# A change to a kernel

A Trainium2 kernel in raw Bass. Each change is traced through the code before it is run; then its result is given, and at the end why.

## The inputs

From the reference program:

~~~python
kernel_name = 'mk_vit_tower_d1_tok_img1024_r4_3bfeac'
~~~

The reference program's inputs, by name, type and shape:

~~~text
x: float32 [16, 4, 128, 256]
L0_tok_w1: float32 [32, 128]
L0_tok_b1: float32 [32]
L0_tok_w2: float32 [512, 32]
L0_tok_b2: float32 [512]
L0_attn_W_qkv: float32 [768, 256]
L0_attn_b_qkv: float32 [768]
L0_attn_W_o: float32 [256, 256]
L0_attn_b_o: float32 [256]
L0_ffn_gate_w: float32 [64, 256]
L0_ffn_gate_bias: float32 [64]
L0_ffn_eg_w: float32 [64, 128, 256]
L0_ffn_eu_w: float32 [64, 128, 256]
L0_ffn_ed_w: float32 [64, 256, 128]
L0_ffn_sg_w: float32 [256, 256]
L0_ffn_su_w: float32 [256, 256]
L0_ffn_sd_w: float32 [256, 256]
~~~

## The kernel

This version passes the check below. Parts that the changes do not touch are left out, as marked.

~~~python
import concourse.bass as bass
from concourse import mybir
from contextlib import ExitStack
F32 = mybir.dt.float32
BF16 = mybir.dt.bfloat16
I32 = mybir.dt.int32
ALU = mybir.AluOpType
ACT = mybir.ActivationFunctionType
AX = mybir.AxisListType.X
SP, PE, POOL = mybir.EngineType.SP, mybir.EngineType.PE, mybir.EngineType.Pool
SCALAR, VECTOR = mybir.EngineType.Activation, mybir.EngineType.DVE
P = 128
NB = 16
NG = 4
D = 256
KT = D // P
TOKENS = NB * P
# ... lines 18 to 21 left out
E, INTER, TOPK = 64, 128, 6
EG, TOPG = 8, 4
EPS = 1e-5
BIG = 3.0e38
# ... lines 26 to 29 left out
W_AT, TO_AT = D, D + 1
# ... lines 31 to 38 left out
NY = 4
NFIN = 6
NROW = 4
# ... lines 42 to 46 left out
C_AT = {}
for _name, _n in (("ident", P), ("tri", P), ("tri_t", P), ("pick", GH), ("before", P), ("half", 2), ("term", 3), ("ebase", E),
                  ("dest", NB * TOPK), ("spill", 1 + NY), ("upto", E), ("tile", NTAB)):
    C_AT[_name] = (_at, _n)
    _at += _n
C_COLS = _at
def wait(eng, sem, n):
    if not isinstance(n, int) or n > 0:
        eng.wait_ge(sem, n)
def build(nc, x, w1t, b1, w2t, b2, wqkv, bqkv, wo, bo, gate, gbias, sgu, sd, wexp, const, out):
    ds = bass.ds
    slots_dram = nc.dram_tensor("slot_rows", (SLOTS + DEAD * P, ROW), F32, kind="Internal").ap()
    y_dram = nc.dram_tensor("y_rows", (TOKENS * TOPK + NY * P, D), F32, kind="Internal").ap()
    with ExitStack() as ctx:
# ... lines 61 to 66 left out
        const_sb = sb("const_sb", [P, C_COLS])
        def c(name, rows=P):
            at, n = C_AT[name]
# ... lines 70 to 91 left out
        gate_sb = sb("gate_sb", [P, KT, E])
# ... lines 93 to 103 left out
        h_all = sb("h_all", [P, NB, D])
        st = sb("st", [P, 2, 6])
        mv = sb("mv", [P, 2, 2])
        rs = sb("rs", [P, 2, 2])
# ... lines 108 to 110 left out
        mrs = sb("mrs", [P, 2, 2])
# ... lines 112 to 120 left out
        shift_t = sb("shift_t", [P, P], BF16)
# ... lines 122 to 124 left out
        o_sb = sb("o_sb", [P, D])
        ont = sb("ont", [P, KT, P])
# ... lines 127 to 134 left out
        top8 = sb("top8", [P, 9])
        topr = sb("topr", [P, E + 2])
        tsum = sb("tsum", [P, 1])
        tinv = sb("tinv", [P, 2])
        sel_b = sb("sel_b", [P, 2, E], BF16)
        selsum = sb("selsum", [P, E + 1], BF16)
        key = sb("key", [P, E])
        key8 = sb("key8", [P, 8])
# ... lines 143 to 158 left out
        more_turns = sb("more_turns", [1, 1], I32)
# ... lines 160 to 163 left out
        early_rows = xring[:].rearrange("p (i k) n -> p i k n", k=TOPK)
        def row_of(img):
            n = img % NROW
            return row[:, n, :, :] if n < NROW - 2 else early_rows[:, n - NROW + 2, :, :]
# ... lines 168 to 170 left out
        x2t_all = x_sb[:].rearrange("p b g d -> p (b g) d")
        at = NB * D
        sth = flat[:, at:at + 2 * 2 * D].rearrange("p (m n) -> p m n", m=2)
        at += 2 * 2 * D
        sht = flat[:, at:at + 4 * 2 * D].rearrange("p (t m n) -> p t m n", t=2, m=2)
        at += 4 * 2 * D
        fin_sb = flat[:, at:at + NFIN * TOPK * D].rearrange("p (i k n) -> p i k n", k=TOPK, n=D)
# ... lines 178 to 181 left out
        psQ, psO, psA, psX, psC = ps[0:4], ps[4], ps[5], ps[6], ps[7]
# ... lines 183 to 185 left out
        def S(name):
            if name not in s:
                s[name] = sem(name)
            return s[name]
        weights_in = {name: S(f"{name}_in") for name in ("w1", "b1", "w2", "b2", "wqkv", "bqkv", "wo", "bo", "gbias",
                                                         "gate", "sgu", "sd")}
        const_in = S("const_in")
        x_in = [S(f"x_in{i}") for i in range(7)]
        for name in ("consts_ready", "sum_act", "sum_dve", "tok_chain", "tok_hid", "tok_tanh",
                     "tok_h", "bv_spread", "bv_projected", "bias_joined", "tok_w", "tok_shift", "tok_exp",
# ... lines 196 to 202 stand in the diff
                     "tab_ready", "xt_done", "xt_ready",
                     "up_done", "silu_done", "h_ready", "h_turned", "ht_ready", "down_done", "pads_zero", "pads_ready", "y_ready",
                     "fin_half", "fin_pair", "fin_ready"):
            S(name)
        scattered = [S(f"scattered{i}") for i in range(NROW)]
        padded = S("padded")
        w_in = [S(f"w_in{q}") for q in range(U)]
        xt_in = [S(f"xt_in{q}") for q in range(U)]
        y_out = [S(f"y_out{a}") for a in range(NY)]
        stored = S("stored")
        fin_in = [S(f"fin_in{j}") for j in range(NFIN)]
# ... lines 214 to 217 left out
        PARTS = ((0, 1), (1, 4), (4, 8), (8, 12), (12, NB))
        PART_AT = {0: 2, 3: 3, 7: 4}
        ACT_SUMS = {-3: (0, 1, 2), -1: (4, 5), 0: (8,), 1: (9,), 2: (10, 11), 3: (12,), 4: (13,), 5: (14,), 6: (15,)}
        DVE_SUMS = {-3: (3,), -1: (6, 7)}
        def part_at(part):
            bank, col = ((psA, 0), (psX, 0), (psC, 0), (psC, E), (psC, E))[part]
# ... lines 224 to 227 left out
        def has(b, lo=0, hi=NB - 1):
            return not isinstance(b, int) or lo <= b <= hi
# ... lines 230 to 252 left out
        def _(sp):
            def load_image(j):
                sp.dma_start(x_sb[:, j, :, :], x[j].rearrange("g c d -> c g d")).then_inc(x_in[j], 16)
            load_image(0)
            sp.dma_start(w1_sb[:], w1t).then_inc(weights_in["w1"], 16)
            sp.dma_start(b1_sb[:], b1).then_inc(weights_in["b1"], 16)
            sp.dma_start(w2_sb[:], w2t).then_inc(weights_in["w2"], 16)
            sp.dma_start(b2_sb[:], b2).then_inc(weights_in["b2"], 16)
            load_image(1)
            sp.dma_start(const_sb[:], const).then_inc(const_in, 16)
            load_image(2)
            load_image(3)
            sp.dma_start(wqkv_sb[:], wqkv).then_inc(weights_in["wqkv"], 16)
            sp.dma_start(bqkv_sb[:], bqkv).then_inc(weights_in["bqkv"], 16)
            sp.dma_start(wo_sb[:], wo).then_inc(weights_in["wo"], 16)
            sp.dma_start(bo_sb[:], bo.to_broadcast([P, D])).then_inc(weights_in["bo"], 16)
            for j in range(1, 4):
                sp.dma_start(x_sb[:, 4 * j:4 * j + 4, :, :].rearrange("p b g d -> p (b g) d"),
                             x[4 * j:4 * j + 4].rearrange("b g c d -> c (b g) d")).then_inc(x_in[3 + j], 16)
            sp.dma_start(gbias_sb[:], gbias.to_broadcast([P, E])).then_inc(weights_in["gbias"], 16)
            sp.dma_start(gate_sb[:], gate).then_inc(weights_in["gate"], 16)
            sp.dma_start(sgu_sb[:], sgu).then_inc(weights_in["sgu"], 16)
            sp.dma_start(sd_sb[:], sd).then_inc(weights_in["sd"], 16)
            sp.wait_ge(S("pads_ready"), 1)
            sp.dma_start(slots_dram[0:SLOTS, :].rearrange("(e r) n -> r e n", e=E)[0:P],
                         pads[:, 0:1, :].to_broadcast([P, E, ROW])).then_inc(padded, 16)
            for k in range(0, DEAD, NY):
                sp.dma_start(slots_dram[SLOTS + k * P:SLOTS + (k + NY) * P, :].rearrange("(a r) n -> r a n", a=NY),
                             pads[:, 1:1 + NY, :]).then_inc(padded, 16)
            sp.wait_ge(padded, 16 + 16 * (DEAD // NY))
            for n in range(NROW):
                sp.wait_ge(scattered[n], 16 * TOPK * NB // NROW)
            sp.wait_ge(S("tab_ready"), TABLES)
            def load_tile(t):
                u, uq = t + 1, (t + 1) % U
                at, slot, ex, fresh = loaded(tab_i[0:1, ds(u, 1), :].rearrange("p a b -> p (a b)"), SP,
                                             (SLOTS + (DEAD - 1) * P, RING - 1, E - 1, 1))
                wait(sp, S("down_done"), u - RING + 1)
                sp.dma_start(wring[:, ds(slot, 1), :], wexp[ds(ex, 1)].rearrange("a p d -> p a d"),
# ... lines 292 to 308 stand in the diff
            nc.gpsimd.memset(pads[:], 0.0).then_inc(S("pads_zero"), 1)
            pool.wait_ge(S("pads_zero"), 1)
            nc.gpsimd.tensor_copy(pads[:, :, TO_AT:TO_AT + 1].rearrange("p a o -> p (a o)").bitcast(I32),
                                  c("spill").bitcast(I32)).then_inc(S("pads_ready"), 1)
            def roots(lo, hi, n, to):
                nc.gpsimd.tensor_tensor(rs[:, to, lo:hi], rv[:, lo:hi], minus_half[:, lo:hi], ALU.pow).then_inc(
                    S("rooted"), 1)
                pool.wait_ge(S("rooted"), n)
                nc.gpsimd.tensor_tensor(mrs[:, to, lo:hi], nm[:, lo:hi], rs[:, to, lo:hi], ALU.mult).then_inc(
                    S("root_ready"), 1)
            nc.gpsimd.memset(minus_half[:], -0.5).then_inc(S("half_set"), 1)
            pool.wait_ge(S("half_set"), 1)
            for n in range(2):
                pool.wait_ge(S("var_ready"), 2 * n + 2)
                roots(n, n + 1, n + 1, 1)
            pool.wait_ge(S("bias_joined"), 1)
            def split(ins, n):
                ins.then_inc(S("bias_split"), 1)
                pool.wait_ge(S("bias_split"), n)
# ... lines 328 to 336 left out
            nc.gpsimd.tensor_tensor(bo_rows[:], bo_term[:, 0, :], bo_term[:, 2, :], ALU.add).then_inc(
                S("bias_rows"), 1)
            def step(b, par):
                e = b - 3
                def scatter(choices):
                    for k in choices:
                        nc.gpsimd.indirect_dma_start(
                            out=slots_dram,
                            out_offset=bass.IndirectOffsetOnAxis(ap=slot_ix[:, e % NROW, k:k + 1], axis=0),
# ... lines 346 to 359 stand in the diff
            image_loop(pool, step, -2, NB + 2)
            pool.wait_ge(S("tab_ready"), TABLES)
            def scatter_tile(t):
                q, a = t % U, t % NY
                pool.wait_ge(S("y_ready"), t + 1)
                wait(pool, y_out[a], 16 * (t // NY))
                pool.sem_inc(S("pool_step"), 1)
                nc.gpsimd.indirect_dma_start(
                    out=y_dram,
                    out_offset=bass.IndirectOffsetOnAxis(ap=xring[:, q, TO_AT:TO_AT + 1].bitcast(I32), axis=0),
                    in_=y[:, a, :], in_offset=None, bounds_check=TOKENS * TOPK + NY * P - 1,
# ... lines 371 to 373 left out
        def _(act):
            summed = [0]
            def sum_image(b):
                act.wait_ge(x_in[min(b, 3 + b // 4)], 16)
                if summed[0]:
                    act.wait_ge(S("sum_act"), summed[0])
                summed[0] += 1
                nc.scalar.activation(junk, x_sb[:, b, :, :].rearrange("p g d -> p (g d)"), ACT.Identity,
                                     accum_out=xsum[:, b:b + 1]).then_inc(S("sum_act"), 1)
            def mixing_tanh(part):
                lo, hi = PARTS[part]
                act.wait_ge(S("tok_hid"), 2 * part + 1)
                nc.scalar.activation(gel[:, 3, lo:hi], gel[:, 2, lo:hi], ACT.Tanh, scale=0.7978845608028654).then_inc(
                    S("tok_tanh"), 1)
            def mixing_exp(part):
                lo, hi = PARTS[part]
                act.wait_ge(S("tok_shift"), part + 1)
                nc.scalar.activation(wexpd[:, lo:hi, :], wshift[:, lo:hi, :], ACT.Exp).then_inc(S("tok_exp"), 1)
            sum_image(0)
            mixing_tanh(0)
            sum_image(1)
            mixing_exp(0)
            sum_image(2)
            def shared_silu(j):
                for m in range(2):
                    act.wait_ge(S("gu_done"), 4 * j + m + 1)
                    wait(act, S("sh_chain"), 2 * (j - 1) + m + 1)
                    nc.scalar.activation(sth[:, m, :], psG[m][:], ACT.Silu).then_inc(S("gu_silu"), 1)
            def step(b, par):
                a, v, cc, d, q = b + 2, b + 1, b - 1, b - 2, 1 - par
                if b == 1:
                    mixing_exp(2)
                def exp(g):
                    act.wait_ge(S("keyed_done"), b + 1)
                    wait(act, S("pv_done"), NGRP * (b - 1) + g + 1)
                    nc.scalar.activation(probt[:, g].rearrange("p a k -> p (a k)"), psQ[g][:], ACT.Exp).then_inc(
                        S("exp_done"), 1)
                def keys(m):
                    for half in range(2):
                        last = nc.scalar.activation(kpair[:, par, m, half, :], psA[:, (2 + m) * P:(3 + m) * P],
                                                    ACT.Identity, bias=bk_half[:, m, half:half + 1],
                                                    scale=c("half")[:, half:half + 1])
                    last.then_inc(S("k_ready"), 1)
# ... lines 417 to 454 stand in the diff
                if has(d):
# ... lines 456 to 465 stand in the diff
                    if b == -2:
                        act.wait_ge(S("qk_bias"), 2)
# ... lines 468 to 481 stand in the diff
                    shared_silu(0)
            image_loop(act, step, -2, NB + 1)
            act.wait_ge(S("tab_ready"), TABLES)
            nc.scalar.activation(silu[:, 0, :], silu[:, 1, :], ACT.Silu)
            def turned(v):
                act.wait_ge(S("h_turned"), v + 1)
                wait(act, S("down_done"), v - 1)
                nc.scalar.copy(ht[:, v % 2, :], ps[4 + v % 2][:, 0:P]).then_inc(S("ht_ready"), 1)
            def tile_step(t):
                u = t + 1
                act.wait_ge(S("xt_done"), u + 1)
                wait(act, S("up_done"), u - 1)
                nc.scalar.copy(xt[:, u % 2].rearrange("p a k -> p (a k)"), psT[u % 2][:, 0:D]).then_inc(
                    S("xt_ready"), 1)
                if t >= 0:
                    act.wait_ge(S("up_done"), t + 1)
                    wait(act, S("h_ready"), t - 1)
# ... lines 499 to 505 left out
            for b in range(NB):
                act.wait_ge(S("fin_ready"), b + 1)
                act.dma_start(out[b * P:(b + 1) * P, :], h_all[:, b, :]).then_inc(stored, 16)
            act.wait_ge(stored, 16 * NB)
        @block.vector
        def _(dve):
# ... lines 512 to 531 left out
            def sum_image(b):
                dve.wait_ge(x_in[min(b, 3 + b // 4)], 16)
                nc.vector.reduce_sum(xsum[:, b:b + 1], x_sb[:, b, :, :].rearrange("p g d -> p (g d)"),
                                     axis=AX).then_inc(S("sum_dve"), 1)
            def lk(ins):
                link(ins, "tok_chain", 0, tok)
            def hidden(part):
                lo, hi = PARTS[part]
                at = part_at(part)[0]
# ... lines 541 to 546 left out
                nc.vector.tensor_tensor(g[2], g[0], g[1], ALU.mult).then_inc(S("tok_hid"), 1)
# ... lines 548 to 553 left out
                nc.vector.tensor_copy(before_b[:], c("before"))
                nc.vector.tensor_copy(base_b[:], c("ebase"))
                nc.vector.tensor_copy(upto_b[:], c("upto", E)).then_inc(S("consts_ready"), 1)
            def gelu(part):
# ... lines 558 to 560 left out
                nc.vector.scalar_tensor_tensor(out=g[4], in0=g[3], scalar=1.0, in1=g[0],
                                               op0=ALU.add, op1=ALU.mult).then_inc(S("tok_hid"), 1)
            def shift(part):
                lo, hi = PARTS[part]
                n, at = hi - lo, part_at(part)[1]
# ... lines 566 to 571 left out
                nc.vector.tensor_tensor(wshift[:, lo:hi, :], wtok[:, lo:hi, :],
                                        wsm[:, 0, lo:hi].unsqueeze(2).to_broadcast([P, n, NG]),
                                        ALU.subtract).then_inc(S("tok_shift"), 1)
# ... lines 575 to 587 left out
            def image(t, img):
                return t[:, ds(img, 1), :].rearrange("p a d -> p (a d)")
            def mix(a, g):
                hb = image(h_all, a)
                xg = x_sb[:, ds(a, 1), g, :].rearrange("p a d -> p (a d)")
                wg = wtok[:, ds(a, 1), g:g + 1].rearrange("p a d -> p (a d)")
# ... lines 594 to 600 left out
            def apply(src, dst, which):
                return nc.vector.tensor_scalar(dst, src, mv[:, which, 0:1], rs[:, 1, which:which + 1],
                                               ALU.subtract, ALU.mult)
            def terms(lo, hi):
                nc.vector.tensor_scalar(rv[:, lo:hi], mv[:, lo:hi, 1], EPS, None, ALU.add).then_inc(S("var_ready"), 1)
                nc.vector.tensor_scalar(nm[:, lo:hi], mv[:, lo:hi, 0], -1.0, None, ALU.mult).then_inc(
                    S("var_ready"), 1)
            def nmax_of(b, half):
                dve.wait_ge(S("scores_done"), b + 1)
                two = slice(2 * half, 2 * half + 2)
                nc.vector.tensor_reduce(nmax[:, two, :], ps_low[:, two, :].rearrange("p g (a k) -> p g a k", a=GH),
                                        axis=AX, op=ALU.max, negate=True).then_inc(S("shift_parts"), 1)
            def shift_of(b, part):
                dve.wait_ge(S("shift_parts"), 3 * b + 2 + part)
                if part == 0:
                    wait(dve, S("shift_turned"), b)
# ... lines 617 to 620 left out
            o3 = psX[:].rearrange("p (h d) -> p h d", d=2 * HD)
            def den_of(cc):
                dve.wait_ge(S("ot_turned"), cc + 1)
                nc.vector.reciprocal(rden[:], o3[:, :, HD:HD + 1].rearrange("p h o -> p (h o)")).then_inc(
                    S("c2_chain"), 1)
            def normalise(cc):
                dve.wait_ge(S("c2_chain"), cc + 1)
                wait(dve, S("o_transposed"), cc)
                nc.vector.tensor_tensor(o_sb[:].rearrange("p (h d) -> p h d", d=HD), o3[:, :, 0:HD],
# ... lines 630 to 635 stand in the diff
                    dve.wait_ge(S("gate_tanh"), d + 1)
                    nc.vector.scalar_tensor_tensor(out=score[:], in0=gth[:], scalar=0.5, in1=gbias_half[:],
                                                   op0=ALU.mult, op1=ALU.add).then_inc(S("score_read"), 1)
                    return
# ... lines 640 to 646 stand in the diff
                if k == 1:
                    done(nc.vector.tensor_reduce(gmx[:, 0:EG], score[:].rearrange("p (g e) -> p g e", g=EG),
                                                 axis=AX, op=ALU.max))
                elif k == 2:
                    done(nc.vector.max(gmx8[:], gmx[:]))
                elif k == 3:
                    done(nc.vector.match_replace(gmr[:], gmx8[:], gmx[:], -BIG))
                elif k == 4:
                    done(nc.vector.tensor_scalar(gsel[:], gmr[:, 0:EG], -BIG, None, ALU.is_equal))
                elif k == 5:
                    done(nc.vector.tensor_tensor(mk[:, 0:E].rearrange("p (g e) -> p g e", g=EG),
                                                 score[:].rearrange("p (g e) -> p g e", g=EG),
                                                 gsel[:].unsqueeze(2).to_broadcast([P, EG, EG]), ALU.mult))
# ... lines 660 to 685 stand in the diff
                    dve.wait_ge(S("key_read"), d + 1)
                    nc.vector.max(key8[:], key[:]).then_inc(S("d_chain"), 1)
                elif k == 2:
# ... lines 689 to 694 stand in the diff
                elif k == 4:
                    dve.wait_ge(S("d_chain"), 2)
                    nc.vector.tensor_tensor(wjunk[:], wjunk[:], masked[:, q, 0:E].unsqueeze(1).to_broadcast([P, TOPK, E]),
                                            ALU.mult).then_inc(S("d_chain"), 1)
                elif k == 5:
                    dve.wait_ge(S("d_chain"), 3)
                    nc.vector.reduce_sum(wraw[:], wjunk[:], axis=AX).then_inc(S("d_chain"), 1)
                elif k == 6:
                    dve.wait_ge(S("d_chain"), 4)
                    nc.vector.tensor_scalar(row_of(d)[:, :, W_AT:W_AT + 1].rearrange("p k o -> p (k o)"), wraw[:],
                                            tinv[:, q:q + 1], None, ALU.mult).then_inc(S("row_ready"), 1)
            def shared_mul(j):
                for m in range(2):
                    dve.wait_ge(S("gu_silu"), 2 * j + m + 1)
                    dve.wait_ge(S("gu_done"), 4 * j + 3 + m)
                    wait(dve, S("shared_done"), 4 * (j - 1))
                    nc.vector.tensor_tensor(sht[:, j % 2, m, :], sth[:, m, :], psU[m][:], ALU.mult).then_inc(
                        S("sh_chain"), 1)
            def shared_out(j):
                for n in range(4):
                    hb = h_all[:, 4 * j + n, :]
                    dve.wait_ge(S("shared_done"), 4 * j + n + 1)
                    nc.vector.tensor_tensor(hb, hb, psD[n % 2][:, 0:D], ALU.add).then_inc(S("h2_ready"), 1)
            def step(b, par):
                a, v, cc, d, e, q = b + 3, b + 1, b - 1, b - 2, b - 3, 1 - par
# ... lines 720 to 724 left out
                lo, hi = 0 if has(a) else 1, 2 if has(cc) else 1
                ln = [0]
                def norm_step(ins):
                    ins.then_inc(S("ln_chain"), 1)
                    ln[0] += 1
                def aggregate():
                    at = ln[0]
                    dve.wait_ge(S("root_ready"), b + 3)
                    for w in range(lo, hi):
                        dve.wait_ge(S("ln_chain"), at)
                        norm_step(nc.vector.bn_aggr(mv[:, w, :], st[:, w, :]))
                def root_terms():
                    dve.wait_ge(S("ln_chain"), ln[0])
                    terms(lo, hi)
                def placed(k):
                    if has(e):
                        place(e, q, k)
                def routed(k):
                    if has(d):
                        route(d, par, k)
# ... lines 745 to 755 stand in the diff
                        hidden(PART_AT[b])
                    if b - 1 in PART_AT:
                        shift(PART_AT[b - 1])
                if has(cc):
                    normalise(cc)
                if has(b):
                    nmax_of(b, 1)
# ... lines 763 to 800 stand in the diff
                routed(7)
                if hi > lo:
                    root_terms()
                for k in range(8, ROUTE):
                    routed(k)
                if b in PART_AT:
                    gelu(PART_AT[b])
                if b > 1 and b - 1 in PART_AT:
                    weights(PART_AT[b - 1])
            def first_norm(n):
# ... lines 811 to 814 left out
                nc.vector.bn_stats(st[:, n, :], image(h_all, n)).then_inc(S("ln_chain"), 1)
                dve.wait_ge(S("ln_chain"), n + 1)
                nc.vector.bn_aggr(mv[:, n, :], st[:, n, :]).then_inc(S("first_stats"), 1)
                dve.wait_ge(S("first_stats"), n + 1)
                terms(n, n + 1)
            def first_apply(n):
                dve.wait_ge(S("root_ready"), n + 1)
                apply(image(h_all, n), xn[:, n, :], n).then_inc(S("ln1_done"), 1)
            first_norm(0)
            for img in DVE_SUMS[-3]:
                sum_image(img)
# ... lines 826 to 829 left out
            nc.vector.tensor_tensor(bk_half[:], bqkv_sb[:, 2:4].unsqueeze(2).to_broadcast([P, 2, 2]),
                                    c("half").unsqueeze(1).to_broadcast([P, 2, 2]), ALU.mult).then_inc(S("qk_bias"), 1)
            gelu(1)
            nc.vector.tensor_copy(bv_wide[:], bqkv_sb[:, 4:6].unsqueeze(2).to_broadcast([P, KT, P])).then_inc(
# ... lines 834 to 840 left out
            nc.vector.tensor_tensor(bo_sb[:], bo_sb[:], psC[:, 0:D], ALU.add).then_inc(S("bias_joined"), 1)
# ... lines 842 to 880 left out
            def weigh(v):
                a = v % NY
                dve.wait_ge(S("down_done"), v + 1)
                wait(dve, y_out[a], 16 * (v // NY))
                nc.vector.tensor_scalar(y[:, a, :], ps[6 + v % 2][:, 0:D], xring[:, v % U, W_AT:W_AT + 1], None,
                                        ALU.mult).then_inc(S("y_ready"), 1)
            def tile_step(t):
                dve.wait_ge(xt_in[t % U], 16 * (t // U) + 16)
                dve.wait_ge(S("silu_done"), t + 1)
                wait(dve, S("h_turned"), t - 1)
# ... lines 891 to 898 left out
            for b in range(NB + 2):
                if b in MUL_AT:
                    shared_mul(MUL_AT[b])
                if b < NB:
                    f = fin_sb[:, b % NFIN, :, :]
                    dve.wait_ge(fin_in[b % NFIN], 16 * (b // NFIN) + 16)
                    nc.vector.tensor_tensor(f[:, 0:3, :], f[:, 0:3, :], f[:, 3:6, :], ALU.add).then_inc(
                        S("fin_half"), 1)
                if b >= 2:
                    f = fin_sb[:, (b - 2) % NFIN, :, :]
                    dve.wait_ge(S("fin_pair"), 2 * (b - 2) + 2)
                    nc.vector.tensor_tensor(h_all[:, b - 2, :], f[:, 0, :], f[:, 2, :], ALU.add).then_inc(
# ... lines 911 to 923 left out
        def _(pe):
            def mm(*a, **k):
                return nc.tensor.matmul(*a, **k)
            def both(dst, lhs, rhs):
                for k in range(KT):
                    last = mm(dst, lhs(k), rhs(k), start=k == 0, stop=k == KT - 1)
                return last
            def mixing_in(part):
                lo, hi = PARTS[part]
                at = part_at(part)[0]
                pe.wait_ge(weights_in["w1"], 16)
                for name, sums in (("sum_act", ACT_SUMS), ("sum_dve", DVE_SUMS)):
                    pe.wait_ge(S(name), sum(img < hi for part_of in sums.values() for img in part_of))
                mm(at, w1_sb[:], xsum[:, lo:hi], start=True, stop=True).then_inc(S("tok_h"), 1)
            def mixing_out(part):
                lo, hi = PARTS[part]
                n, at = hi - lo, part_at(part)[1]
                pe.wait_ge(weights_in["w2"], 16)
                pe.wait_ge(S("tok_hid"), 2 * part + 2)
# ... lines 943 to 949 left out
            def shared_up(j, m):
                pe.wait_ge(S("x2t_ready"), 4 * j + 4)
# ... lines 952 to 954 left out
            def shared_down(j):
                pe.wait_ge(S("sh_chain"), 2 * j + 2)
                for n in range(4):
                    wait(pe, S("h2_ready"), 4 * j + n - 1)
# ... lines 959 to 965 left out
            def step(b, par):
                a, v, cc, d, e, q = b + 2, b + 1, b - 1, b - 2, b - 3, 1 - par
# ... lines 968 to 972 left out
                def scores():
                    pe.wait_ge(S("k_ready"), 2 * b + 2)
                    pe.wait_ge(S("q_ready"), 2 * b + 2)
                    wait(pe, S("exp_done"), NGRP * b)
                    for m in range(2):
                        for g in range(NGRP):
                            at = 32 * g
# ... lines 980 to 982 left out
                    for r in range(4):
                        for g in range(NGRP):
                            at, n = 32 * g, P - 32 * r
# ... lines 986 to 990 left out
                def turn_shift():
                    pe.wait_ge(S("shift_ready"), b + 1)
                    wait(pe, S("ot_ready"), b)
                    mm(psO[:, 0:P], shift_b[:].rearrange("p g n -> p (g n)"), ident_b[:], start=True,
                       stop=True).then_inc(S("shift_turned"), 1)
                def keyed():
                    pe.wait_ge(S("shift_copied"), b + 1)
                    for j in range(GH):
                        m, half = j // 2, j % 2
                        for g in range(NGRP):
                            at = 32 * g
                            mm(psQ[g][:, j * P:(j + 1) * P], kpair[at:at + 32, par, m, half, :],
                               qt[at:at + 32, par, m, :], start=j == 0, stop=False)
                    for j in range(GH):
                        for g in range(NGRP):
                            at = 32 * g
                            mm(psQ[g][:, j * P:(j + 1) * P], pick_b[at:at + 32, j, :], shift_t[at:at + 32, :],
                               start=False, stop=False)
                    for r in range(3, -1, -1):
                        for g in range(NGRP):
                            at, n = 32 * g, 32 * r + 32
                            last = mm(psQ[g][32 * r:32 * r + 32, :].rearrange("p (a k) -> p a k", a=GH)[:, :, 0:n],
                                      ident_b[at:at + 32, at:at + 32],
                                      tri_tb[at:at + 32, P - n:P].unsqueeze(1).to_broadcast([32, GH, n]),
                                      start=False, stop=True)
                    last.then_inc(S("keyed_done"), 1)
                def pv(g):
# ... lines 1018 to 1020 left out
                    for j in range(GH):
                        last = mm(psO[32 * j:32 * j + 32, g * P:(g + 1) * P], vaug[:, par, 2 * g + j % 2 + 8 * (j // 2), :],
                                  probt[:, g, j, :], start=True, stop=True)
                    last.then_inc(S("pv_done"), 1)
                def two(dst, src, done):
                    for k in range(KT):
                        last = nc.tensor.transpose(dst[:, k * P:(k + 1) * P], src[:, k * P:(k + 1) * P], ident)
                    last.then_inc(S(done), 1)
                def project():
                    for m in (2, 3, 0, 1):
                        last = both(psA[:, m * P:(m + 1) * P], lambda k: wqkv_sb[:, k, m * P:(m + 1) * P],
# ... lines 1032 to 1035 left out
                if has(cc):
                    pe.wait_ge(S("ot_ready"), cc + 1)
                    wait(pe, S("gate_tanh"), cc - 1)
                    for g in range(NGRP):
                        last = nc.tensor.transpose(psX[:, g * P:(g + 1) * P], ot_sb[:, g, :], ident)
                    last.then_inc(S("ot_turned"), 1)
                if has(e):
                    pe.wait_ge(S("sel_ready"), e + 1)
                    wait(pe, S("counted"), e)
                    if b in PART_AT:
                        mixing_in(PART_AT[b])
                    if b - 1 in PART_AT:
                        mixing_out(PART_AT[b - 1])
                    mm(psC[:, 0:E], before_b[:], sel_b[:, q, :], start=True, stop=False)
                    mm(psC[:, 0:E], ones_b[:], base_b[:], start=False, stop=False)
# ... lines 1051 to 1059 stand in the diff
                    two(psX, row_of(d)[:, 0, :], "x2_transposed")
                if has(a):
# ... lines 1062 to 1087 stand in the diff
                    if cc == 0:
                        pe.wait_ge(S("bias_rows"), 1)
                    mm(psC[:, D:2 * D], ones_b[:], bo_rows[:], start=True, stop=False)
# ... lines 1091 to 1096 stand in the diff
                    pe.wait_ge(S("xnt_ready"), a + 1)
                    project()
                shared_between(b, 2)
                if has(b):
                    for g in range(NGRP):
                        pv(g)
                shared_between(b, 3)
                if b == -2:
                    pe.wait_ge(S("bv_spread"), 1)
                    pe.wait_ge(weights_in["wo"], 16)
                    both(psC[:, 0:D], lambda k: bv_wide[:, k, :], lambda k: wo_sb[:, k, :]).then_inc(
# ... lines 1108 to 1110 left out
            image_loop(pe, step, -2, NB + 2)
            pe.wait_ge(S("counted"), NB)
            pe.wait_ge(S("key_read"), NB)
            mm(psX[0:E, 0:1], selsum[:, 0:E], ones_b[:, 0:1], start=True, stop=True)
            mm(psX[0:E, 1:2], selsum[:, 1:E + 1], ones_b[:, 0:1], start=True, stop=True)
            mm(psX[0:1, E:2 * E], ones_b[:, 0:1], selsum[:, 0:E], start=True, stop=True).then_inc(S("t_count"), 1)
            pe.wait_ge(S("t_rows"), 1)
            mm(psX[0:E, 0:1], upto_b[:], nt_b[:], start=True, stop=True).then_inc(S("t_cum"), 1)
            pe.wait_ge(S("t_rows"), 2)
            for k in range(3):
                mm(psX[0:1, k * NTAB:(k + 1) * NTAB], nt_f[:, k:k + 1], past[:], start=True, stop=True)
            mm(psC[0:1, 0:NTAB], nt_f[:, 3:4], past[:], start=True, stop=True).then_inc(S("t_past"), 1)
# ... lines 1123 to 1128 left out
            def turn_h(v):
                pe.wait_ge(S("h_ready"), v + 1)
                wait(pe, S("ht_ready"), v - 1)
                nc.tensor.transpose(ps[4 + v % 2][:, 0:P], hm[:, v % 2, :], ident).then_inc(S("h_turned"), 1)
            def down(v):
                pe.wait_ge(S("ht_ready"), v + 1)
                wait(pe, S("y_ready"), v - 1)
                mm(ps[6 + v % 2][:, 0:D], ht[:, v % 2, :], wring[:, ds(slots[v], 1), KT * 2 * INTER:WCOLS],
                   start=True, stop=True).then_inc(S("down_done"), 1)
            def tile_step(t):
                u, uq = t + 1, (t + 1) % U
                pe.wait_ge(xt_in[uq], 16 * (u // U) + 16)
                wait(pe, S("xt_ready"), u - 1)
# ... lines 1142 to 1150 left out
                wait(pe, S("h_ready"), t - 1)
                both(psS[t % 2][:, 0:2 * INTER], lambda k: xt[:, t % 2, k, :],
                     lambda k: wring[:, ds(slots[t], 1), k * 2 * INTER:(k + 1) * 2 * INTER]).then_inc(
# ... lines 1154 to 1166 left out
            def late_up(j, m):
# ... lines 1168 to 1172 left out
                both((psG + psU)[m][:], lambda k: sgu_sb[:, k, m * P:(m + 1) * P],
                     lambda k: x2t_all[:, 4 * j:4 * j + 4, k * P:(k + 1) * P]).then_inc(S("gu_done"), 1)
# ... lines 1175 to 1197 left out
def kernel(x, L0_tok_w1, L0_tok_b1, L0_tok_w2, L0_tok_b2, L0_attn_W_qkv, L0_attn_b_qkv, L0_attn_W_o, L0_attn_b_o,
# ... lines 1199 to 1207 left out
    def put(name, v):
        at, n = C_AT[name]
# ... lines 1210 to 1222 left out
    at = (np.arange(NB)[None, :, None] * P + p[:, None, None]) * TOPK + np.arange(TOPK)
# ... lines 1224 to 1253 left out
~~~

## The check

Each version is built for the chip and then run in the instruction-level simulator with its race detector on. The run must end, and the outputs must be finite and agree with the reference within bounds. A version can fail by a data race, a semaphore race, a deadlock, NaN or inf, wrong values, a read of memory that it has not written, or a refusal by the build. The simulator fills memory that was never written with NaN and refuses most reads of bytes that still belong to an earlier tile.

## Change 1, to the kernel above

~~~diff
--- before.py
+++ after.py
@@ -196,7 +196,7 @@
                      "mix_chain", "ln1_done", "xn_transposed", "xnt_ready", "qk_done", "q_ready", "k_ready",
                      "qk_bias", "v_done", "v_ready", "scores_done", "shift_parts", "shift_ready", "shift_turned",
                      "shift_copied", "keyed_done", "exp_done", "pv_done", "ot_ready", "ot_turned", "c2_chain", "o_ready",
-                     "o_transposed", "ont_ready", "bias_split", "bias_rows", "proj_done", "ln_chain", "x2_ready", "var_ready", "root_ready", "rooted", "first_stats", "half_set",
+                     "o_transposed", "ont_ready", "bias_split", "bias_rows", "proj_done", "ln_chain", "x2_ready", "var_ready", "root_ready", "rooted", "rows_ready", "first_stats", "half_set",
                      "x2_transposed", "x2t_ready", "gate_done", "gate_tanh", "g_chain", "score_read", "sel_ready",
                      "pos_done", "key_read", "d_chain", "pool_step", "gu_done", "gu_silu", "sh_chain", "counted",
                      "shared_done", "h2_ready", "row_ready", "t_chain", "t_count", "t_cum", "t_past", "t_rows",
@@ -292,17 +292,21 @@
                              cond=fresh).then_inc(w_in[uq], 16)
                 wait(sp, y_out[uq % NY], 16 * ((u - U) // NY + 1))
                 sp.dma_start(xring[:, uq, :], slots_dram[ds(at, P), :]).then_inc(xt_in[uq], 16)
+            def load_rows(b):
+                wait(sp, S("fin_ready"), b - NFIN + 1)
+                sp.dma_start(fin_sb[:, b % NFIN, :, :].rearrange("p k d -> p (k d)"),
+                             y_dram[b * P * TOPK:(b + 1) * P * TOPK, :].rearrange(
+                                 "(p k) d -> p (k d)", k=TOPK)).then_inc(fin_in[b % NFIN], 16)
             def drain(n):
                 sp.wait_ge(xt_in[n % U], 16 * (n // U + 1))
                 sp.wait_ge(w_in[n % U], 16 * (n // U + 1))
                 for a in range(NY):
                     sp.wait_ge(y_out[a], 16 * ((n - 1 - a) // NY + 1))
+                for b in range(NFIN):
+                    load_rows(b)
             tile_loop(sp, load_tile, -1, drain)
-            for b in range(NB):
-                wait(sp, S("fin_ready"), b - NFIN + 1)
-                sp.dma_start(fin_sb[:, b % NFIN, :, :].rearrange("p k d -> p (k d)"),
-                             y_dram[b * P * TOPK:(b + 1) * P * TOPK, :].rearrange(
-                                 "(p k) d -> p (k d)", k=TOPK)).then_inc(fin_in[b % NFIN], 16)
+            for b in range(NFIN, NB):
+                load_rows(b)
         @block.gpsimd
         def _(pool):
             pool.wait_ge(const_in, 16)
@@ -346,14 +350,16 @@
                             in_=row_of(e)[:, k, :], in_offset=None).then_inc(scattered[e % NROW], 16)
                 ahead = TAIL_AHEAD if b == NB else 0
                 if ahead:
+                    pool.wait_ge(S("rows_ready"), e + 1)
                     pool.wait_ge(S("row_ready"), e + 1)
                     scatter(range(ahead))
                 if -2 < b <= NB:
                     pool.wait_ge(S("var_ready"), 2 * b + 8)
                     wait(pool, S("ln1_done"), min(b + 2, NB))
-                    wait(pool, S("x2_ready"), b - 2)
+                    wait(pool, S("rows_ready"), b - 2)
                     roots(0 if has(b + 3) else 1, 2 if has(b - 1) else 1, b + 4, par)
                 if has(e):
+                    pool.wait_ge(S("rows_ready"), e + 1)
                     pool.wait_ge(S("row_ready"), e + 1)
                     pool.sem_inc(S("pool_step"), 1)
                     scatter(range(ahead, TOPK))
@@ -417,38 +423,41 @@
                 def queries(m):
                     nc.scalar.activation(qt[:, par, m, :], psA[:, m * P:(m + 1) * P], ACT.Identity,
                                          bias=bq_small[:, m:m + 1], scale=HD ** -0.5).then_inc(S("q_ready"), 1)
-                for img in ACT_SUMS.get(b, ()):
-                    sum_image(img)
-                if b > 1 and b - 1 in PART_AT:
-                    mixing_exp(PART_AT[b - 1])
+                if has(d):
+                    act.wait_ge(S("root_ready"), b + 3)
+                    wait(act, scattered[d % NROW], 16 * TOPK * (d // NROW))
+                    nc.scalar.activation(row_of(d)[:, 0, 0:D], h_all[:, d, :], ACT.Identity, bias=mrs[:, q, 1:2],
+                                         scale=rs[:, q, 1:2]).then_inc(S("x2_ready"), 1)
                 if has(a) and a >= 2:
                     act.wait_ge(S("root_ready"), b + 3)
                     wait(act, S("xn_transposed"), a - 1)
                     nc.scalar.activation(xn[:, par, :], h_all[:, a, :], ACT.Identity, bias=mrs[:, q, 0:1],
                                          scale=rs[:, q, 0:1]).then_inc(S("ln1_done"), 1)
-                if has(d):
-                    act.wait_ge(S("root_ready"), b + 3)
-                    wait(act, scattered[d % NROW], 16 * TOPK * (d // NROW))
-                    nc.scalar.activation(row_of(d)[:, :, 0:D], h_all[:, d, :].unsqueeze(1).to_broadcast([P, TOPK, D]),
-                                         ACT.Identity, bias=mrs[:, q, 1:2], scale=rs[:, q, 1:2]).then_inc(
-                        S("x2_ready"), 1)
+                for img in ACT_SUMS.get(b, ()):
+                    sum_image(img)
+                if b > 1 and b - 1 in PART_AT:
+                    mixing_exp(PART_AT[b - 1])
                 if has(v):
                     act.wait_ge(S("v_done"), v + 1)
                     wait(act, S("pv_done"), NGRP * (v - 1))
                     nc.scalar.copy(vaug[:, q, :, 0:HD], psA[:, 0:D].rearrange("p (h d) -> p h d", d=HD)).then_inc(
                         S("v_ready"), 1)
+                if has(cc):
+                    act.wait_ge(S("o_transposed"), cc + 1)
+                    wait(act, S("proj_done"), cc)
+                    nc.scalar.copy(ont[:].rearrange("p a k -> p (a k)"), psC[:, 0:D]).then_inc(S("ont_ready"), 1)
                 if has(d):
                     act.wait_ge(S("x2_transposed"), d + 1)
                     nc.scalar.copy(x2t_all[:, d, :], psX[:, 0:D]).then_inc(S("x2t_ready"), 1)
+                if has(b):
+                    act.wait_ge(S("shift_turned"), b + 1)
+                    wait(act, S("keyed_done"), b)
+                    nc.scalar.copy(shift_t[:], psO[:, 0:P]).then_inc(S("shift_copied"), 1)
                 if has(a):
                     act.wait_ge(S("xn_transposed"), a + 1)
                     wait(act, S("v_done"), a - 1)
                     nc.scalar.copy(xnt[:, par].rearrange("p a k -> p (a k)"), psA[:, 0:D]).then_inc(
                         S("xnt_ready"), 1)
-                if has(cc):
-                    act.wait_ge(S("o_transposed"), cc + 1)
-                    wait(act, S("proj_done"), cc)
-                    nc.scalar.copy(ont[:].rearrange("p a k -> p (a k)"), psC[:, 0:D]).then_inc(S("ont_ready"), 1)
                 if b == -2:
                     mixing_tanh(1)
                     mixing_exp(1)
@@ -456,10 +465,11 @@
                     act.wait_ge(S("gate_done"), d + 1)
                     wait(act, S("score_read"), d)
                     nc.scalar.activation(gth[:], psX[:, 0:E], ACT.Tanh, scale=0.5).then_inc(S("gate_tanh"), 1)
+                    nc.scalar.activation(row_of(d)[:, 1:TOPK, 0:D],
+                                         h_all[:, d, :].unsqueeze(1).to_broadcast([P, TOPK - 1, D]),
+                                         ACT.Identity, bias=mrs[:, q, 1:2], scale=rs[:, q, 1:2]).then_inc(
+                        S("rows_ready"), 1)
                 if has(b):
-                    act.wait_ge(S("shift_turned"), b + 1)
-                    wait(act, S("keyed_done"), b)
-                    nc.scalar.copy(shift_t[:], psO[:, 0:P]).then_inc(S("shift_copied"), 1)
                     for g in range(NGRP):
                         exp(g)
                 if has(a):
@@ -468,14 +478,13 @@
                     act.wait_ge(S("qk_done"), a + 1)
                     wait(act, S("keyed_done"), a - 1)
                     for m in range(2):
+                        queries(m)
+                    for m in range(2):
                         keys(m)
                 if has(b):
                     act.wait_ge(S("pv_done"), NGRP * (b + 1))
                     wait(act, S("ot_turned"), b)
                     nc.scalar.copy(ot_sb[:].rearrange("p a k -> p (a k)"), psO[:]).then_inc(S("ot_ready"), 1)
-                if has(a):
-                    for m in range(2):
-                        queries(m)
                 if b in PART_AT:
                     mixing_tanh(PART_AT[b])
                 if isinstance(b, int) and b == NB + 1:
@@ -630,6 +639,7 @@
                                         rden[:].unsqueeze(2).to_broadcast([P, HEADS, HD]), ALU.mult).then_inc(
                     S("o_ready"), 1)
             ROUTE = 11
+            NEEDS = {2: 1, 3: 2, 4: 3, 5: 4, 6: 5, 7: 6, 8: 6, 9: 7, 10: 8}
             def route(d, q, k):
                 if k == 0:
                     dve.sem_clear(S("g_chain"))
@@ -640,7 +650,7 @@
                 if k == 1:
                     dve.wait_ge(S("score_read"), d + 1)
                 else:
-                    dve.wait_ge(S("g_chain"), k - 1)
+                    dve.wait_ge(S("g_chain"), NEEDS[k])
                 mk = masked[:, q, :]
                 def done(ins):
                     ins.then_inc(S("g_chain"), 1)
@@ -660,26 +670,25 @@
                 elif k == 6:
                     done(nc.vector.max(top8[:, 0:8], mk))
                 elif k == 7:
+                    done(nc.vector.reduce_sum(tsum[:], top8[:, 2:9], axis=AX))
+                elif k == 8:
                     done(nc.vector.match_replace(topr[:], top8[:, 0:8], mk, -BIG))
-                elif k == 8:
-                    nc.vector.tensor_scalar(sel_b[:, q, :], topr[:, 0:E], -BIG, None, ALU.is_equal).then_inc(
-                        S("sel_ready"), 1)
-                    done(nc.vector.reduce_sum(tsum[:], top8[:, 2:9], axis=AX))
                 elif k == 9:
                     done(nc.vector.reciprocal(tinv[:, q:q + 1], tsum[:]))
                 elif k == 10:
-                    dve.wait_ge(S("x2_ready"), d + 1)
-                    at = C_AT["dest"][0]
-                    done(nc.vector.tensor_copy(
-                        row_of(d)[:, :, TO_AT:TO_AT + 1].rearrange("p k o -> p (k o)").bitcast(I32),
-                        const_sb[:, ds(at + TOPK * d, TOPK)].bitcast(I32)))
-                elif k == ROUTE:
-                    pass
+                    nc.vector.tensor_scalar(sel_b[:, q, :], topr[:, 0:E], -BIG, None, ALU.is_equal).then_inc(
+                        S("sel_ready"), 1)
+            def destinations(d):
+                dve.wait_ge(S("x2_ready"), d + 1)
+                at = C_AT["dest"][0]
+                nc.vector.tensor_copy(row_of(d)[:, :, TO_AT:TO_AT + 1].rearrange("p k o -> p (k o)").bitcast(I32),
+                                      const_sb[:, ds(at + TOPK * d, TOPK)].bitcast(I32))
             def place(d, q, k):
                 if k == 0:
                     dve.sem_clear(S("d_chain"))
                     dve.wait_ge(S("pos_done"), d + 1)
                     nc.vector.tensor_tensor(key[:], psC[:, 0:E], sel_b[:, q, :], ALU.mult).then_inc(S("key_read"), 1)
+                elif k == 7:
                     nc.vector.tensor_tensor(selsum[:, 0:E], selsum[:, 0:E], sel_b[:, q, :], ALU.add).then_inc(
                         S("counted"), 1)
                 elif k == 1:
@@ -689,6 +698,7 @@
                     dve.wait_ge(S("d_chain"), 1)
                     nc.vector.tensor_scalar(slot_ix[:, d % NROW, :], key8[:, 0:TOPK], 1.0, None, ALU.subtract)
                 elif k == 3:
+                    dve.wait_ge(S("d_chain"), 1)
                     nc.vector.tensor_tensor(wjunk[:], key[:].unsqueeze(1).to_broadcast([P, TOPK, E]),
                                             key8[:, 0:TOPK].unsqueeze(2).to_broadcast([P, TOPK, E]),
                                             ALU.is_equal).then_inc(S("d_chain"), 1)
@@ -745,11 +755,12 @@
                 def mixed(g):
                     if has(a):
                         mix(a, g)
+                mixed(0)
+                mixed(1)
                 if has(b):
                     nmax_of(b, 0)
                 if has(cc):
                     den_of(cc)
-                mixed(0)
                 placed(0)
                 if has(e):
                     if b in PART_AT:
@@ -763,38 +774,35 @@
                 placed(1)
                 if has(b):
                     shift_of(b, 0)
-                mixed(1)
-                if has(b):
                     shift_of(b, 1)
-                placed(2)
                 placed(3)
                 mixed(2)
-                routed(0)
+                placed(2)
                 placed(4)
-                routed(1)
                 mixed(3)
                 if b == -1:
                     for img in DVE_SUMS[-1]:
                         sum_image(img)
                 if b == 0:
                     hidden(2)
-                routed(2)
+                placed(5)
                 if hi > lo:
                     dve.sem_clear(S("ln_chain"))
-                placed(5)
-                routed(3)
                 if has(cc):
                     dve.wait_ge(S("proj_done"), cc + 1)
                     norm_step(nc.vector.tensor_tensor(image(h_all, cc), image(h_all, cc), psC[:, D:2 * D], ALU.add))
-                routed(4)
                 placed(6)
+                if has(d):
+                    destinations(d)
+                if has(cc):
+                    dve.wait_ge(S("ln_chain"), 1)
+                    norm_step(nc.vector.bn_stats(st[:, 1, :], image(h_all, cc)))
+                placed(7)
+                for k in range(0, 6):
+                    routed(k)
                 if has(a):
                     dve.wait_ge(S("mix_chain"), NG)
                     norm_step(nc.vector.bn_stats(st[:, 0, :], image(h_all, a)))
-                routed(5)
-                if has(cc):
-                    dve.wait_ge(S("ln_chain"), 1)
-                    norm_step(nc.vector.bn_stats(st[:, 1, :], image(h_all, cc)))
                 routed(6)
                 if hi > lo:
                     aggregate()
@@ -1051,9 +1059,18 @@
                     mm(psC[:, 0:E], ones_b[:], selsum[:, 0:E], start=False, stop=True).then_inc(S("pos_done"), 1)
                 shared_between(b, 0)
                 if has(v):
+                    pe.wait_ge(S("k_ready"), 2 * v + 2)
                     pe.wait_ge(S("q_ready"), 2 * v + 2)
                     both(psA[:, 0:D], lambda k: xnt[:, q, k, :], lambda k: wqkv_sb[:, k, 2 * D:3 * D]).then_inc(
                         S("v_done"), 1)
+                if has(cc):
+                    pe.wait_ge(S("o_ready"), cc + 1)
+                    wait(pe, S("key_read"), e + 1)
+                    if has(e) and b in PART_AT:
+                        pe.wait_ge(S("tok_hid"), 2 * PART_AT[b] + 1)
+                    if has(e) and b - 1 in PART_AT:
+                        pe.wait_ge(S("tok_shift"), PART_AT[b - 1] + 1)
+                    two(psC, o_sb, "o_transposed")
                 if has(d):
                     pe.wait_ge(S("x2_ready"), d + 1)
                     wait(pe, S("o_ready"), min(cc + 1, NB))
@@ -1062,26 +1079,12 @@
                     pe.wait_ge(S("ln1_done"), a + 1)
                     wait(pe, S("v_ready"), a)
                     two(psA, xn[:, par, :], "xn_transposed")
-                if has(cc):
-                    pe.wait_ge(S("o_ready"), cc + 1)
-                    wait(pe, S("key_read"), e + 1)
-                    if has(e) and b in PART_AT:
-                        pe.wait_ge(S("tok_hid"), 2 * PART_AT[b] + 1)
-                    if has(e) and b - 1 in PART_AT:
-                        pe.wait_ge(S("tok_shift"), PART_AT[b - 1] + 1)
-                    two(psC, o_sb, "o_transposed")
                 shared_between(b, 1)
                 if b == -2:
                     mixing_out(1)
                     pe.wait_ge(weights_in["wqkv"], 16)
                 if b == 0:
                     mixing_in(2)
-                if has(d):
-                    pe.wait_ge(S("x2t_ready"), d + 1)
-                    both(psX[:, 0:E], lambda k: x2t_all[:, d, k * P:(k + 1) * P], lambda k: gate_sb[:, k, :]).then_inc(
-                        S("gate_done"), 1)
-                if has(b):
-                    turn_shift()
                 if has(cc):
                     pe.wait_ge(S("ont_ready"), cc + 1)
                     wait(pe, S("x2_ready"), cc)
@@ -1091,6 +1094,12 @@
                     for k in range(KT):
                         last = mm(psC[:, D:2 * D], ont[:, k, :], wo_sb[:, k, :], start=False, stop=k == KT - 1)
                     last.then_inc(S("proj_done"), 1)
+                if has(b):
+                    turn_shift()
+                if has(d):
+                    pe.wait_ge(S("x2t_ready"), d + 1)
+                    both(psX[:, 0:E], lambda k: x2t_all[:, d, k * P:(k + 1) * P], lambda k: gate_sb[:, k, :]).then_inc(
+                        S("gate_done"), 1)
                 if has(b):
                     keyed()
                 if has(a):
~~~

### Trace

1. Inventory, in diff order.
- Names: semaphore `rows_ready` is added.
- SP: `load_rows(b)` is factored out. Images 0..5 load inside `drain`, images 6..15 after `tile_loop`. It touches `fin_sb`, `fin_in`, `fin_ready`.
- Pool: waits on `rows_ready` are added before scatters, and replace the `x2_ready` wait before `roots`.
- ACT: `x2_ready` now covers row copy 0 only, and copies 1..5 signal `rows_ready` after the gate tanh. Sums, `ont`, `shift_t` and `queries` change places.
- DVE `route`: a `NEEDS` table, k 7/8/10 reshuffled, and `destinations` split out.
- DVE `place`: `selsum` moves to k 7, k 3 gains a wait, and k 3 runs before k 2.
- DVE `step`: `mixed`, `placed`, `routed` and `bn_stats` are reordered.
- PE: a `k_ready` wait before `v`, `o_transposed` earlier, and the gate after projection and `turn_shift`.

2. SP. For b in 0..5, `wait(sp, S("fin_ready"), b - NFIN + 1)` has arguments -5..0, so no wait is emitted. Slots 0..5 are written once, and b=6 then waits for `fin_ready` 1. The loads follow the `y_out` waits of `drain`. `fin_sb` starts at 4096+1024+2048 = 7168 elements and ends at 16384, so it misses `x2t_all`, `sth` and `sht`. Is `drain` executed once per run? `tile_loop` is left out, so its calls are not visible. A second executed `drain` would load six images twice. No printed line shows one, so this stays a residual risk.

3. ACT row copies. Is a partly written row ever scattered? Pool waits `S("rows_ready"), e + 1` both before `scatter(range(ahead))` and before the main scatter. For e=13 at b=16 that is 14, reached when ACT finishes d=13 at step 15. PE's `two(psX, row_of(d)[:, 0, :], ...)` reads copy 0 alone, covered by `x2_ready` d+1. Copies 1..5 are disjoint bytes. Slot reuse is held by `wait(act, scattered[d % NROW], ...)` ahead of copy 0, and copies 1..5 are later on the same queue.

4. Do copies 1..5 read overwritten `rs`/`mrs`? ACT step b reads index q. Pool step b writes par, and pool step b+1 writes step b's q. That step waits `rows_ready` (b+1)-2 = b-1, which is d+1 for step b. At b=2, pool step 3 waits 1, and ACT step 2 supplies it. Is `h_all[:, d, :]` changed under the read? The `shared_out` update descends from `gu_silu`, and the printed `shared_silu(0)` runs at the end of ACT step 17, behind every row copy. Closed there.

5. `route`. A clear at k 0; k 1..6 bring `g_chain` to 6. k 7 waits 6 and sums `top8` (7). k 8 waits 6 and makes `topr` (8). k 9 waits `NEEDS[9]` = 7 for `tsum` (9). k 10 waits 8 for `topr`. Could k 8's increment satisfy the wait for 7 before k 7 finishes? The skill's PSUM page calls the VectorE queue strict FIFO, and two increments are needed before 8, so 7 without k 7 would need an overtaking. k 9's increment has no direct wait before the next clear. The next step's `place` waits `key_read`, signalled by a later DVE instruction, before `routed(0)`. That also orders `tinv` before `place` k 6.

6. `place`. The order is 0, 1, 3, 2, 4, 5, 6, 7. k 1 gives `d_chain` 1; k 3 waits 1 and gives 2; k 2 waits 1 and reads `key8`, which k 1 finished; k 4 waits 2 (3); k 5 waits 3 (4); k 6 waits 4. `slot_ix` from k 2 precedes k 6's `row_ready`, which Pool waits on. `selsum` at k 7 is written after `pos_done`, so PE has read the old value. The next PE step waits `counted` e; the tail waits `counted` NB. `sel_b[:, q]` is the buffer that `route` is not writing.

7. `destinations(d)` waits `x2_ready` d+1, behind which the `scattered` wait stands, so old scatters have read the slot. It writes column 257 while ACT writes 0..255. Its result is covered by `row_ready` in the next step.

8. `ln_chain`. With both images: add gives 1, cc's `bn_stats` waits 1 and gives 2, a's gives 3, and `aggregate` waits `at` = 3. With only a it waits 1; with only cc, 2. `mixed(0)` and `mixed(1)` now open the step. The body of `mix` and its chain clear are left out, but the old `mixed(0)` also preceded `placed(0)`, and in a middle step such as b=8 the waits formerly ahead of it (`scores_done`, `ot_turned`) do not descend from the previous step's tail on DVE. The move removes no visible order.

9. PE banks. psA: queries now precede keys, so a `q_ready` wait alone would let PE overwrite psA under keys. `pe.wait_ge(S("k_ready"), 2 * v + 2)` closes it: two keys signals per image, 2v+2 after image v. psC: `o_transposed` waits `o_ready`, `key_read`, and the mixing signals; projection waits `ont_ready`. DVE's read of the projection precedes `sel_ready` on its FIFO queue, and the next positions matmul waits that. At b=2, without e, `o_ready` for cc=1 follows the add for cc=0. psX: ot transposes, `o_ready`, x2 transpose, `x2t_ready`, gate, tanh; the next use waits `gate_tanh` cc-1. psO: `keyed` waits `shift_copied`, then `pv` writes.

10. Deadlock, middle step b=8. ACT: x2, xn, v copy, `ont`, x2t, shift copy, xnt, tanh, rows, exps, queries, keys, ot. PE: v, o, x2 and xn transposes, projection (needs `ont`), `turn_shift`, gate (needs x2t), `keyed` (needs shift copy), project, `pv`. DVE: normalise, shift, projection add, then `routed(0)` waiting tanh. Each wait points to something earlier. DVE reaches `shift_of` without any ACT work of this step, and ACT's shift copy comes after the `ont` that PE needs. At b=4, `mixing_exp` waits `tok_shift`, which precedes normalise on DVE and depends only on the prior tanh. At b=16, `ahead` needs `row_ready` 14 from `placed(6)`, which waits for nothing Pool owes in that step, and `aggregate` needs only the previous step's roots. No cycle.

11. ACT sums moved behind x2 and xn. `x2t_all[:, d]` overwrites x_sb image d//4, summed long before. The definition of `junk` is left out; no conflict is visible. `queries` before the ot copy writes `qt[par]` after `wait(act, S("keyed_done"), a - 1)` = b+1, so `keyed` has finished reading it.

12. Weighing. Every visible reorder carries its wait. The riskiest new access is the late write of row copies 1..5, closed by `pool.wait_ge(S("rows_ready"), e + 1)` and by the `rows_ready` wait before `roots`. The remaining doubt is the hidden `tile_loop` around `drain`, which would show as a race or wrong values. The forecast is a pass.

Verdict before the run: it passes the check (chance of passing: 75 in 100).

### Result

The version passed the check. It also gave the right result on a Trainium2 chip.

## Why change 1 passed

A near version failed with a data race:

~~~text
RaceCondition: Single-core race (core 0)
READ(key8) without proper synchronization with prior op WRITE(key8) which is DVE instruction #633, but this READ is only synchronized with DVE instructions through #631.
Prior Instruction I-10859 : DVE Max wait:S[key_read]>=14 out=[dt.float32@key8_set:[[8, 128], [1, 8]]] in=[dt.float32@key_set:[[64, 128], [1, 64]]]  update:S[d_chain]++1
Current Instruction I-10860 : DVE TensorTensor out=[dt.float32@wjunk_set:[[384, 128], [1, 384]]] in=[dt.float32@key_set:[[64, 128], [0, 6], [1, 64]], dt.float32@key8_set:[[8, 128], [1, 6], [0, 64]]] op=AluOpType.is_equal  update:S[d_chain]++1
~~~

From that version to this one:

~~~diff
--- before.py
+++ after.py
@@ -699,4 +699,5 @@
                     nc.vector.tensor_scalar(slot_ix[:, d % NROW, :], key8[:, 0:TOPK], 1.0, None, ALU.subtract)
                 elif k == 3:
+                    dve.wait_ge(S("d_chain"), 1)
                     nc.vector.tensor_tensor(wjunk[:], key[:].unsqueeze(1).to_broadcast([P, TOPK, E]),
                                             key8[:, 0:TOPK].unsqueeze(2).to_broadcast([P, TOPK, E]),
~~~

The place that could most easily have broken is `place`. The earlier order ran `placed(2)` and then `placed(3)`: k 2 opened with `dve.wait_ge(S("d_chain"), 1)`, and that wait also covered k 3, which reads `key8` and had no wait of its own. The change puts `placed(3)` ahead and `placed(2)` after `mixed(2)`, so k 3 becomes the first reader of `key8` after `nc.vector.max(key8[:], key[:])`. The added `dve.wait_ge(S("d_chain"), 1)` under k 3 restores the order.

The near version differs only by that line. Its message names the pair: I-10859, the `Max` that writes `key8` and updates `d_chain`, and I-10860, the `TensorTensor` into `wjunk`, with no wait and synchronised only through #631 where the write is #633.

The rule comes from the Trainium skill's VectorE page: the DRAIN does not make a same-engine read-after-write safe, so queue order alone is not enough, and a semaphore between the two is one of the things it lists that remove the stale read. The message applies the same rule.

The later counts still fit: k 3 raises `d_chain` to 2, k 2 waits 1, k 4 waits 2. The split row copies are likewise held, by `pool.wait_ge(S("rows_ready"), e + 1)` ahead of each scatter.

The trace in hindsight. The forecast was right. Step 6 decided it with "k 3 waits 1", though step 12 ranked the row copies as riskier. Step 10 is false in "depends only on the prior tanh": at b=4 `mixing_out(3)`, called as `mixing_out(PART_AT[b - 1])`, also stands on PE behind `pe.wait_ge(S("sel_ready"), e + 1)` and `wait(pe, S("counted"), e)`, that is 2 and 1, and behind `ot_ready` 4; all three come from earlier steps, so no cycle follows. Its ACT list for b=8 also leaves out `mixing_exp(4)`, since `PART_AT[7]` is 4; it stands between xn and the v copy, and the same argument covers it. Steps 2, 8 and 11 rested partly on left-out lines (`tile_loop`, the body of `mix`, `junk`); the result settles that none of them fails the check.

To carry over. When VectorE steps are reordered, find the first reader of each result in the new order and check that a semaphore wait that covers the write, or an explicit drain, still stands between the two, since the wait it relied on may have belonged to a step that now comes later.
